# A change to a kernel

A Trainium2 kernel in raw Bass. Each change is traced through the code before it is run; then its result is given, and at the end why.

## The inputs

The reference program's inputs, by name, type and shape:

~~~text
x: float32 [3125, 256]
src: int32 [53125]
dst: int32 [53125]
L0_gnn_W1: float32 [256, 256]
L0_gnn_b1: float32 [256]
L0_gnn_W2: float32 [256, 256]
L0_gnn_b2: float32 [256]
L0_ffn_Wr: float32 [256, 8]
L0_ffn_br: float32 [8]
L0_ffn_ln_g: float32 [8, 256]
L0_ffn_ln_b: float32 [8, 256]
L0_ffn_W1: float32 [8, 256, 1024]
L0_ffn_b1: float32 [8, 1024]
L0_ffn_W2: float32 [8, 1024, 256]
L0_ffn_b2: float32 [8, 256]
L1_gnn_W: float32 [8, 256, 32]
L1_gnn_a: float32 [8, 160]
L1_ffn_gate_w: float32 [256, 16]
L1_ffn_gate_b: float32 [16]
L1_ffn_w1: float32 [16, 256, 512]
L1_ffn_b1: float32 [16, 512]
L1_ffn_w2: float32 [16, 512, 256]
L1_ffn_b2: float32 [16, 256]
L1_ffn_gamma: float32 [256]
L1_ffn_beta: float32 [256]
~~~

## The kernel

This version passes the check below. Parts that the changes do not touch are left out, as marked.

~~~python
import concourse.bass as bass
from concourse import mybir
from contextlib import ExitStack
F32 = mybir.dt.float32
BF16 = mybir.dt.bfloat16
FP16 = mybir.dt.float16
I32 = mybir.dt.int32
ALU = mybir.AluOpType
ACT = mybir.ActivationFunctionType
AX = mybir.AxisListType.X
P = 128
N, D, E = 3125, 256, 53125
# ... lines 13 to 91 left out
def idle_products(nc, c, bank, count):
    for _ in range(count):
        nc.tensor.matmul(bank[:, 0:4 * P].rearrange("p (r e) -> p r e", e=P), c["ones_b"][:, :], c["before_b"][:, :].unsqueeze(1).to_broadcast([P, 4, P]),
                         start=True, stop=True)
# ... lines 96 to 219 left out
        earlier = m.sb("earlier", [P, DEPTH, PIECE * P], FP16)
# ... lines 221 to 400 left out
                nc.tensor.matmul(ps_x[:, BINS:2 * BINS], c["before"][:, :], total[:, :], start=True, stop=True)
# ... lines 402 to 422 left out
                nc.vector.tensor_scalar(later_h[:, :], c["before"][:, :], -1.0, None, ALU.add).then_inc(named, 1)
# ... lines 424 to 563 left out
        nothing = m.sb("nothing", [P, QP], FP16)
# ... lines 565 to 729 left out
    return nc.values_load_multi_w_load_instructions(e["tiles"][0:1, bass.ds(first, count)], engines=[engine], min_val=0, max_val=NT - 1,
                                                    skip_runtime_bounds_check_because="tiles are held under NT when the table is made")[1]
def aggregate(nc, c, e, table, slot_d, acc, bring, lent):
    banks = HALF // 2
    BEFORE = PAIRS
    turns = Q // SLOTS
    with Names(nc, "sum0") as m:
        g = Gather(m, D, rows=[lent[0][:, s, :] if s < LENT else lent[1][:, s - LENT, :] for s in range(SLOTS)])
        pick = [lent[1][:, SLOTS - LENT + h * HALF * P // D:SLOTS - LENT + (h + 1) * HALF * P // D, :].rearrange("p r d -> p (r d)").rearrange("p (s q) -> p s q", q=P)
                for h in range(2)]
        ps = [m.ps(f"ps{i}") for i in range(banks)]
        apart, pick_ready, summed, added, tick = (m.sem(n) for n in ("apart", "pick_ready", "summed", "added", "tick"))
        slot_rows = m.sb("slot_rows", [P, -(-QP // P), P], FP16)
        passed = m.sb("passed", [P, QP + 1])
        ones_q = m.sb("ones_q", [P, QP])
        over = m.sb("over", [P, QP])
        count = m.sb("count", [P, QP], FP16)
        end_hot = m.sb("end_hot", [P, ENDS, P], FP16)
        end_chunk = m.sb("end_chunk", [P, ENDS, QP], FP16)
        within_ps, ends_ps = m.ps("within_ps"), m.ps("ends_ps")
        end_ready, end_placed, ends_kept = (m.sem(n) for n in ("end_ready", "end_placed", "ends_kept"))
        cleared = m.sem("cleared")
        ends_done, slots_ready, slots_turned, rows_kept, rows_out = (m.sem(n) for n in ("ends_done", "slots_ready", "slots_turned", "rows_kept", "rows_out"))
        groups = [(g, min(P, QP - g * P)) for g in range(-(-QP // P))]
        with nc.Block() as block:
            @block.sync
            def _(sp):
                sp.wait_ge(rows_kept, 1)
                for g, n in groups:
                    sp.dma_start(slot_d[g * P:g * P + n, :], slot_rows[0:n, g, :]).then_inc(rows_out, 16)
                sp.wait_ge(rows_out, 16 * len(groups))
                for n, part in enumerate(bring):
                    sp.wait_ge(summed, BEFORE + PAIRS * (n + 1))
                    part(sp)
            @block.gpsimd
            def _(pool):
                for k in range(Q):
                    if k >= SLOTS and k % 2 == 0:
                        pool.wait_ge(summed, BEFORE + (k - SLOTS) // 2 + 1)
                    pool.indirect_dma_start(out=g.rows[k % SLOTS], out_offset=None, in_=table[:, :],
                                            in_offset=bass.IndirectOffsetOnAxis(ap=e["slot_dst"][:, k:k + 1], axis=0)).then_inc(g.landed[k % SLOTS // 2], 16)
            @block.scalar
            def _(act):
                nc.scalar.activation(acc[:, :], c["ones"][:, 0:1].to_broadcast([P, NT * D]), ACT.Copy, scale=0.0).then_inc(cleared, 1)
                act.wait_ge(slots_ready, 1)
                with act.Fori(0, turns) as i:
                    for h in range(2):
                        act.wait_ge(summed, PAIRS * i + HALF // 2 * (h + 1))
                        act.sem_inc(tick, 1)
                        for s in range(HALF):
                            last = nc.scalar.activation(pick[h][:, s, :], c["count_f"][:, 0:P], ACT.Abs, scale=-1.0,
                                                        bias=e["slot_src"][:, bass.ds((2 * i + h) * HALF + s, 1)])
                        last.then_inc(apart, 1)
                        act.wait_ge(apart, 2 * i + h + 1)
                        act.sem_inc(tick, 1)
                        nc.scalar.activation(pick[h], pick[h], ACT.Relu, scale=-1.0, bias=c["ones"][:, 0:1]).then_inc(pick_ready, 1)
            @block.tensor
            def _(pe):
                pe.sem_inc(summed, BEFORE)
                for t in range(NT):
                    pe.wait_ge(end_ready, t + 1)
                    pe.sem_inc(tick, 1)
                    nc.tensor.matmul(within_ps[:, 0:QP], end_hot[:, t % ENDS, :], end_chunk[:, t % ENDS, :], start=(t == 0), stop=(t == NT - 1)).then_inc(end_placed, 1)
                pe.wait_ge(ends_kept, 1)
                nc.tensor.matmul(ends_ps[:, 0:QP], c["ones"][:, :], e["slot_src"][:, :], start=True, stop=True).then_inc(ends_done, 1)
                nc.tensor.matmul(within_ps[:, 0:QP], c["upto"][:, :], e["slot_src"][:, :], start=True, stop=True).then_inc(ends_done, 1)
                pe.wait_ge(slots_ready, 1)
                for group, n in groups:
                    last = nc.tensor.transpose(ends_ps[0:n, group * P:(group + 1) * P], e["slot_src"][:, group * P:group * P + n], c["ident"][:, :])
                last.then_inc(slots_turned, 1)
                with pe.Fori(0, turns) as i:
                    for s in range(SLOTS):
                        k, h = SLOTS * i + s, s // HALF
                        if s % HALF == 0:
                            pe.wait_ge(pick_ready, 2 * i + h + 1)
                        pair = (SLOTS // 2) * i + s // 2
                        if s % 2 == 0:
                            pe.wait_ge(g.landed[s // 2], 32 * i + 32)
                            pe.wait_ge(added, pair + 1)
                            pe.sem_inc(tick, 1)
# ... lines 810 to 815 stand in the diff
                    for j, tile in enumerate(pair):
                        ve.drain()
                        if j == 0:
                            ve.wait_ge(summed, BEFORE + k // 2 + 1)
                        mine = acc[:, bass.ds(tile * D, D)]
                        last = nc.vector.tensor_tensor(mine, mine, ps[s // 2 % banks][:, j * D:(j + 1) * D], ALU.add)
                    last.then_inc(added, 1)
                ve.sem_inc(added, banks)
                nc.vector.memset(ones_q[:, :], 1.0)
                nc.vector.memset(passed[:, 0:1], 0.0)
                ve.drain()
                nc.vector.tensor_tensor_scan(passed[:, 1:QP + 1], ones_q[:, :], ones_q[:, :], 0.0, ALU.mult, ALU.add)
                ve.drain()
                nc.vector.tensor_copy(count[:, :], passed[:, 0:QP])
                ve.drain()
                for t in range(NT):
                    s = t % ENDS
                    if t >= ENDS:
                        ve.wait_ge(end_placed, t - ENDS + 1)
                    nc.vector.tensor_scalar(end_hot[:, s, :], count[:, 0:P], e["end_r"][:, t:t + 1], None, ALU.is_equal)
                    nc.vector.tensor_scalar(end_chunk[:, s, :], count[:, :], e["end_q"][:, t:t + 1], None, ALU.is_equal).then_inc(end_ready, 1)
                ve.wait_ge(end_placed, NT)
                nc.vector.tensor_copy(e["slot_src"][:, :], within_ps[:, 0:QP]).then_inc(ends_kept, 1)
                nc.vector.tensor_scalar(over[:, :], e["slot_node"][:, :], float(NT - 1), float(P), ALU.min, ALU.mult)
                ve.drain()
                ve.wait_ge(ends_done, 2)
                nc.vector.tensor_tensor_scan(passed[:, 1:QP + 1], ones_q[:, :], ends_ps[:, 0:QP], 0.0, ALU.mult, ALU.add)
                nc.vector.tensor_tensor(over[:, :], within_ps[:, 0:QP], over[:, :], ALU.subtract)
                ve.drain()
                nc.vector.tensor_tensor(ones_q[:, :], over[:, :], passed[:, 0:QP], ALU.add)
                ve.drain()
                nc.vector.tensor_scalar(over[:, :], ones_q[:, :], float(P), -float(P + 1), ALU.is_ge, ALU.mult)
                ve.drain()
                nc.vector.tensor_tensor(e["slot_src"][:, :], ones_q[:, :], over[:, :], ALU.add).then_inc(slots_ready, 1)
                ve.drain()
                nc.vector.scalar_tensor_tensor(e["slot_node"][:, :], e["slot_node"][:, :], float(P + 1), e["slot_src"][:, :], ALU.mult, ALU.add)
                nc.vector.tensor_scalar(e["per"][:, :], e["degree"][:, :], 1.0, None, ALU.max)
                ve.drain()
                nc.vector.reciprocal(e["per"][:, :], e["per"][:, :])
                ve.wait_ge(slots_turned, 1)
                for group, n in groups:
                    last = nc.vector.tensor_copy(slot_rows[0:n, group, :], ends_ps[0:n, group * P:(group + 1) * P])
                last.then_inc(rows_kept, 1)
                ve.wait_ge(cleared, 1)
                for i in range(turns):
                    tiles = tiles_of(nc, nc.vector.engine, e, SLOTS * i, SLOTS)
                    for s in range(0, SLOTS, 2):
                        add_pair(SLOTS * i + s, s, tiles[s:s + 2])
                ve.wait_ge(added, banks + Q // 2)
def aggregate_saved(nc, c, e, acc, odd, weight, saved_d):
    banks = HALF // 2
    turns = Q // SLOTS
    FOUR = SLOTS // 4
    MINE = FOUR - 1
    with Names(nc, "sum1") as m:
        rows_in = m.sb("rows", [P, SLOTS, HROW])
        scaled = m.sb("scaled", [P, SLOTS, HROW])
        pick = m.sb("pick", [P, 4, FOUR, P])
        ps = [m.ps(f"ps{i}") for i in range(banks)]
        landed = [m.sem(f"landed{p}") for p in range(PAIRS)]
        apart, pick_ready, chosen, scaled_ready, summed, added, joined, weighed, tick = (
            m.sem(n) for n in ("apart", "pick_ready", "chosen", "scaled_ready", "summed", "added", "joined", "weighed", "tick"))
        count_ps = m.ps("count_ps")
        sums = (acc, odd)
        with nc.Block() as block:
            @block.sync
            def _(sp):
                def load(i, p):
                    h = p // (PAIRS // 2)
                    mine = slice(2 * p % HALF * HROW, (2 * p % HALF + 2) * HROW)
                    sp.dma_start(rows_in[:, 2 * p:2 * p + 2, :].rearrange("p s w -> p (s w)"),
                                 saved_d[bass.ds(2 * i + h, 1), :, mine].rearrange("o p w -> p (o w)")).then_inc(landed[p], 16)
                for p in range(PAIRS):
                    load(0, p)
                with sp.Fori(1, turns) as i:
                    for p in range(PAIRS):
                        sp.wait_ge(scaled_ready, PAIRS * i - PAIRS + p + 1)
                        load(i, p)
            @block.gpsimd
            def _(pool):
# ... lines 896 to 976 left out
def route(nc, layer, c, e, a, x, acc, r, w, gate, gate_bias, z_d, again, bring):
# ... lines 978 to 981 left out
    with Names(nc, f"route{tag}") as m:
# ... lines 983 to 1035 left out
        with nc.Block() as block:
# ... lines 1037 to 1083 left out
            def _(pe):
# ... lines 1085 to 1090 left out
                def multiply(n):
# ... lines 1092 to 1097 left out
                    idle_products(nc, c, total_ps[1], 1 if again else 2)
                idle_products(nc, c, total_ps[1], 8 if again else 28)
# ... lines 1100 to 1288 left out
def experts(nc, layer, c, a, acc, r, w, z_d, ys_d, ending):
# ... lines 1290 to 1294 left out
    with Names(nc, f"experts{tag}") as m:
# ... lines 1296 to 1317 left out
        with nc.Block() as block:
# ... lines 1319 to 1356 left out
            def _(pe):
# ... lines 1358 to 1386 left out
                idle_products(nc, c, out_ps[1], 12)
# ... lines 1388 to 1756 left out
def scores(nc, c, e, split, h_d, saved_d, slot_d, coef, score, node_t, change):
# ... lines 1758 to 1761 left out
    with Names(nc, "scores") as m:
# ... lines 1763 to 1790 left out
        with nc.Block() as block:
# ... lines 1792 to 1818 left out
            def _(pe):
# ... lines 1820 to 1835 left out
                def reduce(i, p, last_turn=False):
# ... lines 1837 to 1846 left out
                    if not last_turn:
                        idle_products(nc, c, idle_ps, 1)
# ... lines 1849 to 2191 left out
~~~

## The check

Each version is built for the chip and then run in the instruction-level simulator with its race detector on. The run must end, and the outputs must be finite and agree with the reference within bounds. A version can fail by a data race, a semaphore race, a deadlock, NaN or inf, wrong values, a read of memory that it has not written, or a refusal by the build. The simulator fills memory that was never written with NaN and refuses most reads of bytes that still belong to an earlier tile. The race detector takes semaphore waits and drains, with what follows from them, as order. Queue order serves between TensorE's matmuls and transposes, except in the row-tile case below; on another engine it does not order a compute instruction's write after an earlier compute instruction's read, whatever the distance. It also counts as data races, when nothing orders them, two engines on one PSUM bank and 32-partition quadrant, reads included; two matmuls from different row tiles of one tiling mode into one bank and quadrant; and two Pool instructions in which different Q7 cores both read or both write the same 16 partitions, the cores being counted from each operand's start partition. A wait on an engine's compute instruction covers its earlier compute instructions. Most reads of SBUF or PSUM bytes last written under another tensor's name are refused, padding included.

## Change 1, to the kernel above

~~~diff
--- before.py
+++ after.py
@@ -810,6 +810,7 @@
                         last = nc.tensor.matmul(ps[s // 2 % banks][:, s % 2 * D:(s % 2 + 1) * D], pick[h][:, s % HALF, :], g.rows[s], start=True, stop=True)
                         if s % 2 == 1:
                             last.then_inc(summed, 1)
+                            idle_products(nc, c, ends_ps, 1)
             @block.vector
             def _(ve):
                 def add_pair(k, s, pair):
~~~

### Trace

1. The diff has one hunk. It is in `aggregate`, in the TensorE loop `with pe.Fori(0, turns) as i:`, inside `if s % 2 == 1:`. After `last.then_inc(summed, 1)` it adds `idle_products(nc, c, ends_ps, 1)`. The touched objects are the PSUM tensor `ends_ps` (columns 0 to 511, all partitions) and the read operands `c["ones_b"]` and `c["before_b"]`. No semaphore, pool or index changes.

2. Operand legality. The helper issues a matmul into `bank[:, 0:4 * P]`, which is 512 fp32 columns or 2048 bytes, exactly one bank. The moving operand is [P, 4, P], so 512 columns, and it repeats through a broadcast read. `ends_ps` comes from `m.ps("ends_ps")`, the same form as `ps{i}`. The helper definition of `m.ps` is left out, but other calls pass such whole banks (`total_ps[1]`, `out_ps[1]`). Both constants are used by the existing helper calls; who fills them is in lines left out. Nothing printed shows an illegal operand.

3. Semaphore counts. The idle matmul carries no increment, and it comes after the one that increments `summed`. `summed` still rises once per pair, starting from `pe.sem_inc(summed, BEFORE)`. Pool, Scalar, Sync and Vector waits keep their meaning, and no wait is added, so no new cycle can form.

4. Who else uses `ends_ps`, in order:
 - TensorE writes column totals, `matmul(ends_ps[:, 0:QP], c["ones"]...)`, incrementing `ends_done`.
 - Vector reads it in `tensor_tensor_scan(passed..., ends_ps[:, 0:QP], ...)`.
 - TensorE waits `slots_ready` and writes transposes, the last incrementing `slots_turned`.
 - Vector waits `slots_turned` and reads `tensor_copy(slot_rows[0:n, group, :], ends_ps[0:n, ...])`, the last incrementing `rows_kept`.
 - New: TensorE writes all 512 columns after each pair.

 The scan is followed by drains and precedes `slots_ready`, so it is ordered ahead of every later TensorE write. The transposes and the idle product are both TensorE; queue order serves there, and both start at row tile 0.

5. Does anything order the `slot_rows` copies before the first idle product? First trip, i = 0, s = 0: TensorE waits `pick_ready >= 1`, `g.landed[0] >= 32` and `added >= 1`. Each has to be traced back.

6. `pick_ready`: Scalar waits `slots_ready >= 1`, then `summed >= HALF // 2`. BEFORE equals PAIRS and TensorE adds it at the start; with two halves of HALF // 2 pairs, that value is covered without any pair being finished. Scalar then runs Abs, waits on its own `apart`, and runs Relu. Vector increments `slots_ready` before its `scalar_tensor_tensor`, the `reciprocal` and the copies, so this chain does not include the copies.

7. `g.landed[0]`: Pool issues gathers k = 0 and 1 with no wait, because `k >= SLOTS` is false. They read `slot_dst`, which has nothing to do with `rows_kept`.

8. `added >= 1`: Vector runs `ve.sem_inc(added, banks)` before the `ones_q` memset, far ahead of the copies. With banks = HALF // 2, pairs 0 to banks - 1 pass on this credit alone. Pair 0 needs only 1, so it always passes.

9. `rows_kept` is waited for by Sync alone, in `sp.wait_ge(rows_kept, 1)`, and TensorE never waits on Sync in this block. At s = 1 the idle product of pair 0 is therefore unordered against the Vector reads of `ends_ps`. They share bytes: the product writes partitions 0 to 127 and columns 0 to 511, while the copies read `0:n` from column 0. They also share bank and quadrants, so this counts as a PSUM bank conflict as well.

10. For pair = banks, TensorE needs `added >= banks + 1`, which needs the first `add_pair`, which is issued after the copies. A wait on a Vector compute instruction covers its earlier compute instructions, so later idle products are ordered. Last trip: no printed reader of `ends_ps` remains. The gap is limited to the first `banks` pairs.

11. Could the Scalar latency close the gap? HALF Abs activations plus a Relu may well take longer than the Vector steps, but duration is not a wait, and the detector accepts only waits and drains. If the write did land first, `slot_rows` would hold ones-products and wrong rows would reach `slot_d`; by timing that is the less likely symptom.

12. Weighing: operands, counts and liveness hold. The one fault is the unordered write of `ends_ps` by the idle products of the first pairs against the `tensor_copy(slot_rows...)` reads. No semaphore path joins them on any schedule. The forecast is a data race on `ends_ps`, met in the first turn.

Verdict before the run: it fails with a data race (chance of passing: 4 in 100).

### Result

The version failed with a data race.

~~~text
PsumBankConflict: PSUM bank conflict (core 0): PE WRITE(sum0_ends_ps) and the earlier DVE READ(sum0_ends_ps) both use PSUM bank 6, partitions 0-31, and nothing orders them: the earlier instruction is DVE instruction #956 and engine PE is only synchronized with DVE instructions through #949.
Prior Instruction I-5306 : DVE TensorCopy out=[dt.float16@sum0_slot_rows_set+384:[[512, 64], [1, 128]]] in=[dt.float32@sum0_ends_ps_set+384:[[512, 64], [1, 128]]]  update:S[sum0_rows_kept]++1
Current Instruction I-5125 :  PE Matmult out=[dt.float32@sum0_ends_ps_set:[[512, 128], [1, 512]]] in=[dt.bfloat16@all_before_b_set:[[128, 128], [0, 4], [1, 128]], dt.bfloat16@all_ones_b_set:[[128, 128], [1, 128]]] start_tensor_calc=True stop_tensor_calc=True tile_size=(128, 128) tile_position=(0, 0) 
~~~

## Why change 1 failed

Another version passed the same check. Against the failing version:

~~~diff
--- before.py
+++ after.py
@@ -810,7 +810,7 @@
                         last = nc.tensor.matmul(ps[s // 2 % banks][:, s % 2 * D:(s % 2 + 1) * D], pick[h][:, s % HALF, :], g.rows[s], start=True, stop=True)
                         if s % 2 == 1:
                             last.then_inc(summed, 1)
-                            idle_products(nc, c, ends_ps, 1)
+                            idle_products(nc, c, within_ps, 1)
             @block.vector
             def _(ve):
                 def add_pair(k, s, pair):
~~~

In the failing version each pair of products is followed by `idle_products(nc, c, ends_ps, 1)`, a full-bank TensorE write. Vector still reads that bank in `tensor_copy(slot_rows[0:n, group, :], ends_ps[0:n, ...])`, which is issued after `slots_ready`.

TensorE's waits before the first idle product reach no Vector instruction later than the `slots_ready` add: they are the earlier `end_ready` and `ends_kept`, `slots_ready` itself (directly and through `pick_ready`), `g.landed[0]`, which reaches only Pool's gathers, and the credit `ve.sem_inc(added, banks)`. `rows_kept` is awaited by Sync alone.

The message gives the gap: the copy is #956, and PE is synchronized through #949. Seven compute instructions follow the `slots_ready` add: one `scalar_tensor_tensor`, one `tensor_scalar`, one `reciprocal` and four copies. #949 is therefore likely that add. The blamed copy has 64 partitions and offset 384, so it is the fourth group.

The deciding rule is in the message and the Trainium skill's "PSUM — Partial Sum Buffer": two engines on one bank and quadrant must be ordered.

The repair passes `within_ps`. Its last printed Vector reader, `tensor_tensor(over[:, :], within_ps[:, 0:QP], ...)`, precedes `slots_ready`, for which TensorE waits. This cures the race.

On a chip nothing orders the pair. An overlap raises `PSUM_COLLISION` and mostly spoils the read, and an earlier write would put wrong rows into `slot_d`. The `Abs` work on Scalar may usually hide it; not run.

The trace in hindsight. The forecast was right. Step 9 decided it: `rows_kept` has one waiter, Sync, so the idle product after pair 0 is unordered with the copies. Steps 6 and 8 supply the proof. The `pick_ready` chain ends at `slots_ready`, and the credit `banks` lets pairs 0 to banks - 1 pass before any `add_pair`.

The message confirms the buffer, the engines and the copy, and its last-synchronized number fits step 6. Step 2 left `m.ps` and the writers of the two constants to lines left out; the printed matmul, with 512 fp32 columns and both constants as operands, and the passing version settle that doubt. Step 11's remark on timing was not run. The trace named no second fault.

To carry over. When filler matmuls are pointed at a PSUM bank that an earlier phase used, find the last read of that bank on the other engine and check that a wait before the first filler covers that read, not an earlier increment or an initial credit.
